# A change to a kernel

A Trainium2 kernel in raw Bass. Each change is traced through the code before it is run; then its result is given, and at the end why.

## The inputs

From the reference program:

~~~python
kernel_name = 'mk_macaron_d1_jaxref_r8_b701f2'
~~~

The reference program's inputs, by name, type and shape:

~~~text
L0_attn_x: float32 [16, 256, 128]
L0_attn_Wq: float32 [128, 512]
L0_attn_Wkv: float32 [128, 128]
L0_attn_Wo: float32 [512, 128]
L0_attn_norm_w: float32 [128]
L0_attn_norm_b: float32 [128]
L0_attn_out_norm_w: float32 [128]
L0_attn_out_norm_b: float32 [128]
L0_ffn_norm1_w: float32 [128]
L0_ffn_norm2_w: float32 [128]
L0_ffn_Wq: float32 [128, 128]
L0_ffn_Wdkv: float32 [64, 128]
L0_ffn_Wuk: float32 [128, 64]
L0_ffn_Wuv: float32 [128, 64]
L0_ffn_Wo: float32 [128, 128]
L0_ffn_ln_g: float32 [64]
L0_ffn_ln_b: float32 [64]
L0_ffn_gate_w: float32 [4, 128]
L0_ffn_gate_b: float32 [4]
L0_ffn_W1: float32 [4, 512, 128]
L0_ffn_b1: float32 [4, 512]
L0_ffn_W2: float32 [4, 128, 512]
L0_ffn_b2: float32 [4, 128]
~~~

## The kernel

This version passes the check below. Parts that the changes do not touch are left out, as marked.

~~~python
from contextlib import ExitStack
import concourse.bass as bass
import numpy as np
from concourse import mybir
F32 = mybir.dt.float32
F32R = mybir.dt.float32r
BF16 = mybir.dt.bfloat16
ALU = mybir.AluOpType
ACT = mybir.ActivationFunctionType
AX = mybir.AxisListType
P = 128
NB, SEQ, D = 16, 256, 128
NT = NB * SEQ // P
# ... lines 14 to 19 stand in the diff
AH, AD = 8, 64
EPS5, EPS6 = 1e-5, 1e-6
BIG = 1e30
GRP = 4
MSCALE = float(MD) ** -0.5
# ... lines 25 to 27 left out
def due(count):
    return max(count, 0) if is_int(count) else count
def value(eng, count):
    return due(count) if is_int(count) else eng.to_reg(count)
def cols(start, size):
    return slice(start, start + size) if is_int(start) else bass.ds(start, size)
def words(view):
    return view.bitcast(F32)
class Tiles:
    pass
def setup_phase(nc, T, A, sem):
    loaded = {name: sem(f"load_{name}") for name in ("x", "small", "w1", "w2")}
    step = sem("setup_step")
    zeroed = sem("setup_zeroed")
    tiles = ExitStack()
    def own(name, shape, dt=F32):
# ... lines 44 to 47 left out
    rows = own("rows", [GR, 2 + 2 * NE])
# ... lines 49 to 51 left out
    small = [
        (T.norm1, A["norm1"]), (T.wdkv, A["wdkv"]), (T.wq, A["wq"]), (T.wq_swap, A["wq_swap"]),
        (T.ln_g, A["ln_g"]), (T.ln_b, A["ln_b"]), (T.wuk, A["wuk"]), (T.wuk_swap, A["wuk_swap"]),
        (T.wuv, A["wuv"]), (T.wo, A["wo"]), (T.cos, A["cos"]), (T.sin, A["sin"]),
        (T.norm2, A["norm2"]), (T.gate, A["gate"]), (T.gate_b, A["gate_b"].to_broadcast([P, NE])),
        (rows, A["gate_sel"]),
        (T.awq, A["awq"]), (T.awk, A["awk"]), (T.awv, A["awv"]), (T.awo, A["awo"]),
# ... lines 59 to 64 stand in the diff
        def _(sp):
            sp.dma_start(T.X[:, :].rearrange("p (t d) -> p t d", d=D),
                         A["x"].rearrange("b (k p) d -> p (b k) d", p=P)).then_inc(loaded["x"], 16)
            sp.dma_start(w1[:, :], A["w1"]).then_inc(loaded["w1"], 16)
            sp.dma_start(w2[:, :], A["w2"]).then_inc(loaded["w2"], 16)
            sp.wait_ge(loaded["x"], 16)
# ... lines 71 to 78 left out
        def _(pool):
# ... lines 80 to 82 left out
            pool.memset(T.neg[:, :, :], 0.0).then_inc(zeroed, 1)
            pool.wait_ge(zeroed, 1)
            for m in (T.ident, T.ident_bf):
                pool.affine_select(out=m[:, :], in_=m[:, :], compare_op=ALU.not_equal, fill=1.0, base=0,
# ... lines 87 to 113 stand in the diff
            dve.tensor_copy(T.b2_rows[:, :], part[:, HID:HID + D])
# ... lines 115 to 130 stand in the diff
        self.bn = sem("mla_bn")
        self.stats = sem("mla_stats")
        self.veps = sem("mla_veps")
        self.rnorm = sem("mla_rnorm")
        self.u = sem("mla_u")
        self.turn = {k: sem(f"mla_{k}_ready") for k, _ in MISC_TURNS}
        self.taken = {k: sem(f"mla_{k}_taken") for k, _ in MISC_TURNS}
# ... lines 138 to 141 left out
        self.latn = sem("mla_latn")
        self.rot = sem("mla_rot")
# ... lines 144 to 150 stand in the diff
        self.mx_done = [sem(f"mla_mx_done{v}") for v in range(MX_BANKS)]
        self.st_full = [sem(f"mla_st_full{s}") for s in range(ST_BANKS)]
        self.exp = [sem(f"mla_exp{s}") for s in range(ST_BANKS)]
# ... lines 154 to 157 left out
def mla_phase(nc, T, S, base):
    tiles = ExitStack()
    with tiles:
        def sb(name, shape, dt=F32):
            return tiles.enter_context(nc.sbuf_tensor(f"mla{base}_{name}", shape, dt))
# ... lines 163 to 175 left out
        latn = sb("latn", [P, KT, LAT])
        latT = sb("latT", [LAT, SEQ])
# ... lines 178 to 185 stand in the diff
        mt_lo = sb("mt_lo", [MH, SEQ], F32R)
        pr = sb("pr", [P, RING, 512])
        ot = sb("ot", [P, 2, GRP, SEQ])
# ... lines 189 to 205 stand in the diff
            here = [(k, i + o) for k, o in MISC_TURNS if ok(i + o)]
            at = [k for k, _ in here].index(kind)
            if at:
                return here[at - 1]
            if is_int(i):
# ... lines 211 to 217 stand in the diff
            pairs = (NB - 3 - first) // 2
            with eng.Fori(0, pairs) as j:
                iteration(j * 2 + first, 1)
                iteration(j * 2 + (first + 1), 0)
            for i in range(2 * pairs + first, NB + 1):
# ... lines 223 to 245 stand in the diff
            def scale_factors(b):
                count0 = value(pool, n(b))
                count1 = value(pool, n(b - 1))
# ... lines 249 to 252 left out
                pool.tensor_scalar(veps[:, 1, :], mv[:, :, 1], 1.0 + EPS6, EPS5 * EPS6,
                                   ALU.mult, ALU.add).then_inc(S.veps, 1)
                pool.wait_ge(S.veps, due(n(b)))
                pool.tensor_tensor(rs[:, :, :], veps[:, :, :], T.neghalf[:, :, 0:KT], ALU.pow).then_inc(S.rnorm, 1)
            def latent_factors(b):
                count0 = value(pool, n(b))
                count1 = value(pool, n(b - 1))
                pool.wait_ge(T.made, 1)
                pool.wait_ge(S.lat_stats, count0)
                pool.wait_ge(S.latn, count1)
# ... lines 263 to 278 stand in the diff
                pool.wait_ge(T.made, 1)
                pool.wait_ge(S.exp[s % ST_BANKS], count0)
# ... lines 281 to 284 left out
                ins = pool.affine_select(out=view, in_=view, compare_op=ALU.is_ge, fill=0.0, base=0,
                                         pattern=[[0, view.shape[1]], [1, P]], channel_multiplier=-1)
                if s % 3 == 2:
                    ins.then_inc(S.masked[s // 3], 1)
            def iteration(i, par):
# ... lines 290 to 302 stand in the diff
        def _(act):
            def copy_out(kind, b, dst, src, func=ACT.Copy, **kw):
                act.wait_ge(S.turn[kind], due(n(b)))
                act.activation(dst, src, func, **kw).then_inc(S.taken[kind], 1)
            def exponentials(b, s):
                act.wait_ge(S.st_full[s % ST_BANKS], due(nu(b, s, ST_BANKS)))
                if s >= RING:
                    act.wait_ge(S.ov_full[(s - RING) // 3], due(n(b)))
# ... lines 311 to 322 stand in the diff
                        act.wait_ge(S.turn["q"], due(n(i + 1)))
                        copy_out("un_t", i + 2, unT[:, :], misc[:, 0:SEQ], scale=T.norm1[:, 0:1])
                    if s == 2 and ok(i - 1):
                        take_products(i - 1, 3, 1 - par)
                    if s == 4 and ok(i + 2):
                        act.wait_ge(S.turn["v"], due(n(i + 1)))
                        copy_out("latent_t", i + 2, latT[:, :], misc[0:LAT, 0:SEQ], ACT.Identity,
# ... lines 330 to 351 stand in the diff
        @block.vector
        def _(dve):
            def row_stats(b):
                for k in range(KT):
                    ins = dve.bn_stats(st6[:, k, :], X[:, cols(b * SEQ + k * D, D)])
                ins.then_inc(S.bn, 1)
                count0 = value(dve, n(b))
                dve.wait_ge(T.made, 1)
                dve.wait_ge(S.bn, count0)
                for k in range(KT):
                    ins = dve.bn_aggr(mv[:, k, :], st6[:, k, :])
                ins.then_inc(S.stats, 1)
            def norm_rows(b):
                dve.wait_ge(S.rnorm, due(n(b)))
                dve.wait_ge(S.turn["un_t"], due(n(b - 1)))
                for k in range(KT):
                    at = cols(b * SEQ + k * D, D)
                    dve.tensor_scalar(U[:, at], X[:, at], mv[:, k, 0:1], rs[:, 0, k:k + 1],
                                      ALU.subtract, ALU.mult)
                    ins = dve.tensor_scalar(un[:, k, :], X[:, at], mv[:, k, 0:1], rs[:, 1, k:k + 1],
                                            ALU.subtract, ALU.mult)
                ins.then_inc(S.u, 1)
            def latent_stats(b):
                dve.wait_ge(S.turn["latent"], due(n(b)))
                dve.tensor_copy(lat[:, :, :], misc[:, 0:KT * LAT].rearrange("p (k c) -> p k c", k=KT))\
                    .then_inc(S.taken["latent"], 1)
                dve.wait_ge(S.taken["latent"], due(n(b)))
# ... lines 379 to 387 left out
            def norm_latents(b):
                dve.wait_ge(S.lat_rnorm, due(n(b)))
                dve.wait_ge(S.turn["latent_t"], due(n(b - 1)))
                for k in range(KT):
                    ins = dve.tensor_scalar(latn[:, k, :], lat[:, k, :], lmv[:, k, 0:1], lrs[:, k:k + 1],
                                            ALU.subtract, ALU.mult)
# ... lines 394 to 400 stand in the diff
            def place_values(b, buf):
                dve.wait_ge(S.taken["v"], due(n(b)))
                dve.wait_ge(S.ov_full[GRP - 1], due(n(b - 2)))
                dve.tensor_copy(va[buf][:, :, :, 0:MD], vst[:, :, :, :]).then_inc(S.va, 1)
            def norm_heads(b, k):
                kind = f"head_t{k}"
                heads = misc[:, :].rearrange("p (h c) -> p h c", c=MW)
                dve.wait_ge(S.turn[kind], due(n(b)))
                dve.reciprocal(rec[:, k, :], heads[:, :, MD]).then_inc(S.recip[k], 1)
                dve.wait_ge(S.recip[k], due(n(b)))
                dve.wait_ge(S.turn["out_t"], due(n(b - 1)))
                dve.tensor_tensor(on[:, k, :, :], heads[:, :, 0:MD],
                                  rec[:, k, :].unsqueeze(2).to_broadcast([P, MH, MD]), ALU.mult)\
                    .then_inc(S.taken[kind], 1)
            def maxima(b, v):
# ... lines 416 to 458 stand in the diff
            def turn(kind, b, buf):
                if kind == "un_t":
                    pe.wait_ge(S.u, due(n(b)))
                    for k in range(KT):
                        ins = pe.transpose(misc[:, k * P:(k + 1) * P], un[:, k, :], T.ident[:, :])
                elif kind == "latent":
                    pe.wait_ge(S.taken["un_t"], due(n(b)))
# ... lines 466 to 475 left out
                elif kind == "k":
                    pe.wait_ge(S.taken["latent_t"], due(n(b)))
# ... lines 478 to 491 left out
                elif kind == "out_t":
                    pe.wait_ge(S.taken["head_t0"], due(n(b)))
                    pe.wait_ge(S.taken["head_t1"], due(n(b)))
# ... lines 495 to 497 left out
                elif kind == "wo":
                    pe.wait_ge(S.taken["out_t"], due(n(b)))
# ... lines 500 to 502 left out
                else:
                    pe.wait_ge(S.mx_done[(SLOTS - 1) % MX_BANKS], due(nu(b, SLOTS - 1, MX_BANKS)))
                    for k in range(KT):
                        ins = pe.transpose(misc[0:MH, k * P:(k + 1) * P], mx[:, k, :], T.ident[:, :])
# ... lines 507 to 513 stand in the diff
                heads = [4 * g + 2 * part, 4 * g + 2 * part + 1] if part < 2 else [4 * g + m for m in range(4)]
                t0 = 0 if part < 2 else P
# ... lines 516 to 537 stand in the diff
            def value_products(b, g, buf):
                if g == 0:
                    pe.wait_ge(S.va, due(n(b)))
# ... lines 541 to 545 left out
                for kt in range(KT):
                    for m in range(GRP):
                        h = 4 * g + m
                        s = 3 * g + (m // 2 if kt == 0 else 2)
                        size = SEQ - kt * P
                        at = (m % 2 if kt == 0 else m) * size
                        ins = pe.matmul(ov[g % 2][MW * m:MW * (m + 1), kt * P:SEQ], va[buf][:, kt, h, :],
                                        pr[:, s % RING, at:at + size], start=(kt == 0), stop=(kt == KT - 1),
                                        skip_group_check=True)
# ... lines 555 to 562 stand in the diff
                            free = value(pe, n(prev[1])) if prev else None
                            if kind == "latent_t":
                                pe.wait_ge(T.made, 1)
                            if prev:
                                pe.wait_ge(S.taken[prev[0]], free)
# ... lines 568 to 577 stand in the diff
                        if ok(i + off):
                            value_products(i + off, g, (par + off) % 2)
            run(pe, iteration)
CT = 4
CN = CT * P
NC = NT // CT
# ... lines 584 to 587 left out
GR = 3 * NE
class MoeSems:
    def __init__(self, sem):
# ... lines 591 to 598 left out
        self.xt = sem("moe_xt")
# ... lines 600 to 615 left out
def moe_phase(nc, T, S, base, out=None):
    tiles = ExitStack()
    with tiles:
        def sb(name, shape, dt=F32):
            return tiles.enter_context(nc.sbuf_tensor(f"moe{base}_{name}", shape, dt))
# ... lines 621 to 645 left out
        X, U = T.X, T.U
        def ok(c):
            return not is_int(c) or 0 <= c < NC
        def n(c):
            return c + (base + 1)
        def m(c, q):
            return (c + base) * (NQ // HR) + (q // HR + 1)
        def run(eng, iteration):
            first = 3 if base == 0 else 1
# ... lines 655 to 663 left out
        def _(sp):
            if out is None:
                return
            rows = out.rearrange("(c b) (k p) d -> c p (b k) d", p=P, b=NB // NC)
            for c in range(NC):
                sp.wait_ge(S.x, n(c))
                sp.dma_start(rows[c], X[:, c * CN:(c + 1) * CN].rearrange("p (t d) -> p t d", d=D))\
                    .then_inc(S.stored, 16)
            sp.wait_ge(S.stored, 16 * NC)
# ... lines 673 to 717 left out
        def _(dve):
# ... lines 719 to 740 left out
            def choose(c):
                def step(k):
# ... lines 743 to 752 left out
                dve.wait_ge(S.pick, step(3))
                dve.tensor_copy(seen[:, :, 1], eq[:, :, 0]).then_inc(S.pick, 1)
                for e in (1, 2):
                    dve.wait_ge(S.pick, step(3 + e))
                    dve.tensor_tensor(seen[:, :, e + 1], seen[:, :, e], eq[:, :, e], ALU.max)\
                        .then_inc(S.pick, 1)
                dve.wait_ge(S.pick, step(6))
# ... lines 760 to 763 left out
            def finish(c):
                dve.wait_ge(S.yt_ready, due(n(c)))
                at = cols(c * CN, CN)
                dve.tensor_tensor(total[:, :], yt[:, :], U[:, at], ALU.add).then_inc(S.sum, 1)
# ... lines 768 to 791 left out
        def _(pe):
# ... lines 793 to 816 left out
            def iteration(i, par):
                for q in range(NQ):
# ... lines 819 to 838 left out
                    if q == 8 and ok(i + 1):
                        c = i + 1
                        pe.wait_ge(S.xt, due(n(c)))
# ... lines 842 to 853 left out
PR4 = 4
PAIRS = AH // 2
# ... lines 856 to 863 stand in the diff
        self.stats = sem("mqa_stats")
        self.sum_eps = sem("mqa_sum_eps")
# ... lines 866 to 868 left out
        self.turn = {k: sem(f"mqa_{k}_ready") for k, _ in MISC_ORDER}
        self.taken = {k: sem(f"mqa_{k}_taken") for k, _ in MISC_ORDER}
# ... lines 871 to 876 left out
        self.mx = [sem(f"mqa_mx{n}") for n in range(2)]
# ... lines 878 to 892 left out
def mqa_phase(nc, T, S):
    tiles = ExitStack()
    with tiles:
        def sb(name, shape, dt=F32):
            return tiles.enter_context(nc.sbuf_tensor(f"mqa_{name}", shape, dt))
# ... lines 898 to 927 left out
        qp = [pb(f"q{n}") for n in range(2)]
        misc = pb("misc")
        block = tiles.enter_context(nc.Block("mqa"))
        X = T.X
        def ok(b):
            return not is_int(b) or 0 <= b < NB
        def n(b):
            return b + 1
        def nh(b, h):
# ... lines 937 to 941 left out
        def before(i, kind):
            here = [(k, i + o) for k, o in MISC_ORDER if ok(i + o)]
            at = [k for k, _ in here].index(kind)
# ... lines 945 to 950 left out
        def run(eng, iteration):
            first = 3
# ... lines 953 to 960 left out
        def take(eng, copy, b, h):
            eng.wait_ge(S.pt_full[h % 2], due(nh(b, h)))
            if h >= PR4:
                eng.wait_ge(S.ov_full[(h - PR4) // 2 % 2], due(np_(b, (h - PR4) // 2)))
            else:
                eng.wait_ge(S.ov_full[(h + AH - PR4) // 2 % 2], due(np_(b - 1, (h + AH - PR4) // 2)))
            copy(pt[:, h % PR4, :, :].rearrange("p t q -> p (t q)"), ptp[:, :]).then_inc(S.pt_sb[h % 2], 1)
        @block.gpsimd
        def _(pool):
# ... lines 970 to 988 left out
            def finish(b):
                pool.wait_ge(S.o_norm, due(n(b)))
                row = lambda t: t[:, :].unsqueeze(1).to_broadcast([P, KT, D])
# ... lines 992 to 995 left out
                at = cols(b * SEQ, SEQ)
# ... lines 997 to 1016 left out
        def _(act):
# ... lines 1018 to 1040 left out
            def iteration(i, par):
                for s in range(AH):
# ... lines 1043 to 1069 left out
                    if s in PAIR_SLOTS:
                        off, p = PAIR_SLOTS[s]
# ... lines 1072 to 1075 left out
        def _(dve):
            def row_stats(b):
                for k in range(KT):
                    ins = dve.bn_stats(st6[:, k, :], X[:, cols(b * SEQ + k * D, D)])
                ins.then_inc(S.bn, 1)
                count0 = value(dve, n(b))
                dve.wait_ge(T.made, 1)
                dve.wait_ge(S.bn, count0)
                for k in range(KT):
                    ins = dve.bn_aggr(mv[:, k, :], st6[:, k, :])
                ins.then_inc(S.stats, 1)
            def norm_rows(b):
                dve.wait_ge(S.rnorm, due(n(b)))
                dve.wait_ge(S.turn["xt"], due(n(b - 1)))
                for k in range(KT):
                    ins = dve.tensor_scalar(xn[:, k, :], X[:, cols(b * SEQ + k * D, D)], mv[:, k, 0:1],
                                            rs[:, k:k + 1], ALU.subtract, ALU.mult)
                ins.then_inc(S.xn, 1)
# ... lines 1094 to 1108 left out
            def out_rows(b):
                dve.wait_ge(S.turn["wo"], due(n(b)))
                dve.tensor_copy(o_sb[:, :, :].rearrange("p k d -> p (k d)"), misc[:, 0:KT * D])\
                    .then_inc(S.taken["wo"], 1)
                dve.wait_ge(S.taken["wo"], due(n(b)))
# ... lines 1114 to 1129 left out
            def iteration(i, par):
                for s in range(AH):
                    if ok(i):
                        maximum(i, s)
                    if s == 3 and ok(i + 1):
# ... lines 1135 to 1137 left out
                        dve.scalar_tensor_tensor(k_lo[buf][:, :], misc[:, 0:SEQ], ASCALE,
                                                 k_hi[buf][:, :].bitcast(F32), op0=ALU.mult, op1=ALU.subtract)\
                            .then_inc(S.taken["kv"], 1)
# ... lines 1141 to 1160 left out
        def _(pe):
            def scores(b, h, buf):
                s = h % 2
                pe.wait_ge(S.q, due(nq(b, h // 2)))
                if h == 0:
                    pe.wait_ge(S.taken["kv"], due(n(b)))
                pe.wait_ge(S.exp[s], due(nh(b, h) - 1))
                for t in range(KT):
# ... lines 1169 to 1171 left out
                    ins = pe.matmul(out, q, k_hi[buf][:, :], start=False, stop=(t == KT - 1),
                                    skip_group_check=True)
                ins.then_inc(S.s_full[s], 1)
            def transposes(b, h):
                s = h % 2
                pe.wait_ge(S.pn[s], due(nh(b, h)))
                pe.wait_ge(S.pt_sb[1 - s], due(nh(b, h - 1) if h else nh(b - 1, AH - 1)))
                for kt in range(KT):
                    for t in range(KT):
                        at = kt * SEQ + t * P
# ... lines 1182 to 1184 left out
            def value_products(b, p, buf):
                for s in range(2):
                    pe.wait_ge(S.pt_sb[s], due(nh(b, 2 * p + s)))
                pe.wait_ge(S.ov_sb[p % 2], due(np_(b, p) - 1))
                for kt in range(KT):
                    for m in range(2):
                        ins = pe.matmul(ovp[p % 2][AD * m:AD * (m + 1), 0:SEQ], vals[buf][:, kt, :],
                                        pt[:, (2 * p + m) % PR4, kt, :], start=(kt == 0), stop=(kt == KT - 1),
                                        skip_group_check=True)
                ins.then_inc(S.ov_full[p % 2], 1)
            def turn(kind, b):
# ... lines 1196 to 1204 left out
                else:
                    for r in range(2):
                        pe.wait_ge(S.ov_sb[r], due(np_(b, PAIRS - 2 + r)))
                    for k in range(KT):
                        for p in range(PAIRS):
                            ins = pe.matmul(misc[:, k * D:(k + 1) * D], oT[:, p, k * P:(k + 1) * P],
                                            T.awo[:, p * D:(p + 1) * D], start=(p == 0), stop=(p == PAIRS - 1))
                return ins
            def iteration(i, par):
# ... lines 1214 to 1221 stand in the diff
                                pe.wait_ge(S.taken[prev[0]], due(n(prev[1])))
                            turn(kind, i + off).then_inc(S.turn[kind], 1)
                    if s in Q_SLOTS and ok(i + 1):
                        b, p = i + 1, Q_SLOTS[s]
                        pe.wait_ge(S.taken["xt"], due(n(b)))
# ... lines 1227 to 1237 left out
                    if s in PAIR_SLOTS:
                        off, p = PAIR_SLOTS[s]
# ... lines 1240 to 1242 left out
def rotary_tables():
    half = MD // 2
    inv_freq = (np.float32(1.0) / np.float32(10000.0) ** (np.arange(half, dtype=np.float32) / np.float32(half)))
    angle = np.arange(SEQ, dtype=np.float32)[:, None] * inv_freq[None, :].astype(np.float32)
# ... lines 1247 to 1259 stand in the diff
        for e in range(NE):
            row = out[part * NE + e]
            row[0] = -1.0 if part > 0 else 0.0
            row[1] = -1.0 if part > 1 else 0.0
# ... lines 1264 to 1291 left out
def build(nc, A, out):
    ctx = ExitStack()
    with ctx:
        def sb(name, shape, dt=F32):
            return ctx.enter_context(nc.sbuf_tensor(name, shape, dt))
        def sem(name):
            return ctx.enter_context(nc.semaphore(name))
        T = Tiles()
        T.made = sem("made")
        T.X = sb("X", [P, NT * D])
        T.U = sb("U", [P, NT * D])
        T.wq, T.wq_swap = sb("wq", [D, P]), sb("wq_swap", [D, P])
        T.wuk, T.wuk_swap = sb("wuk", [LAT, P]), sb("wuk_swap", [LAT, P])
# ... lines 1305 to 1312 stand in the diff
        T.w2_hi, T.w2_lo = sb("w2_hi", [P, NQ * D], F32R), sb("w2_lo", [P, NQ * D], F32R)
        T.gate_rows, T.b2_rows = sb("gate_rows", [GR, NQ * P], BF16), sb("b2_rows", [GR, D], BF16)
        T.awq, T.awk, T.awv = sb("awq", [D, AH * P]), sb("awk", [D, P]), sb("awv", [D, AD])
        T.awo = sb("awo", [P, PAIRS * D])
        T.norm_w, T.norm_b = sb("norm_w", [D, 1]), sb("norm_b", [D, 1])
        T.out_w, T.out_b = sb("out_w", [P, D]), sb("out_b", [P, D])
        T.neghalf = sb("neghalf", [P, 2, KT])
        T.ident, T.ident_bf = sb("ident", [P, P]), sb("ident_bf", [P, P], BF16)
        T.neg = sb("neg", [P, 4, P], BF16)
# ... lines 1322 to 1339 left out
~~~

## The check

Each version is built for the chip and then run in the instruction-level simulator with its race detector on. The run must end, and the outputs must be finite and agree with the reference within bounds. A version can fail by a data race, a semaphore race, a deadlock, NaN or inf, wrong values, a read of memory that it has not written, or a refusal by the build. The simulator fills memory that was never written with NaN and refuses most reads of bytes that still belong to an earlier tile. The race detector takes semaphore waits and drains, with what follows from them, as order. Queue order serves between TensorE's matmuls and transposes, except in the row-tile case below; on another engine it does not order a compute instruction's write after an earlier compute instruction's read, whatever the distance. It also counts as data races, when nothing orders them, two engines on one PSUM bank and 32-partition quadrant, reads included; two matmuls from different row tiles of one tiling mode into one bank and quadrant; and two Pool instructions in which different Q7 cores both read or both write the same 16 partitions, the cores being counted from each operand's start partition. A wait on an engine's compute instruction covers its earlier compute instructions. Most reads of SBUF or PSUM bytes last written under another tensor's name are refused, padding included.

## Change 1, to the kernel above

~~~diff
--- before.py
+++ after.py
@@ -14,6 +14,7 @@
 KT = SEQ // P
 MH, MD = 16, 8
 MW = 32
+HH = MH // 2
 LAT = 64
 NE, HID = 4, 512
 HC = HID // P
@@ -59,6 +60,9 @@
         (T.norm_w, A["norm_w"]), (T.norm_b, A["norm_b"]),
         (T.out_w, A["out_w"].to_broadcast([P, D])), (T.out_b, A["out_b"].to_broadcast([P, D])),
     ]
+    def ones_under_keys(eng, buf):
+        rows = T.stack[buf][4 * MD:4 * MD + 2, :].bitcast(F32).rearrange("p (h c) -> p h c", h=MH)
+        eng.memset(rows[:, :, SEQ:2 * SEQ], 1.0)
     small_count = 16 * (len(small) + 6)
     with tiles, nc.Block("setup") as block:
         @block.sync
@@ -87,27 +91,27 @@
                                    pattern=[[-1, P]], channel_multiplier=1)
             pool.affine_select(out=T.neg[:, :, :], in_=T.neg[:, :, :], compare_op=ALU.is_ge, fill=-BIG, base=0,
                                pattern=[[0, 4], [-1, P]], channel_multiplier=1).then_inc(T.made, 1)
-            for buf in range(2):
-                pool.memset(T.kstack[buf][:, :].bitcast(F32), 0.0).then_inc(zeroed, 1)
-            pool.wait_ge(zeroed, 3)
-            for buf in range(2):
-                pool.memset(T.kstack[buf][4 * MD:4 * MD + 2, :].bitcast(F32), 1.0)
+            pool.memset(T.stack[1][:, :].bitcast(F32), 0.0).then_inc(zeroed, 1)
+            pool.wait_ge(zeroed, 2)
+            ones_under_keys(pool, 1)
         @block.vector
         def _(dve):
+            dve.memset(T.stack[0][:, :].bitcast(F32), 0.0).then_inc(step, 1)
+            dve.wait_ge(step, 1)
+            ones_under_keys(dve, 0)
             for buf in range(2):
-                dve.memset(T.qstack[buf][:, :].bitcast(F32), 0.0)
                 dve.memset(T.va[buf][:, :, :, :], 1.0)
             dve.wait_ge(loaded["small"], small_count)
             dve.tensor_copy(near[:, :], bias[:, :]).then_inc(step, 1)
-            dve.wait_ge(step, 1)
+            dve.wait_ge(step, 2)
             dve.scalar_tensor_tensor(rest[:, :], near[:, :], rows[:, 0:1], bias[:, :], op0=ALU.mult, op1=ALU.add)\
                 .then_inc(step, 1)
-            dve.wait_ge(step, 2)
+            dve.wait_ge(step, 3)
             dve.tensor_copy(near[:, :], rest[:, :]).then_inc(step, 1)
-            dve.wait_ge(step, 3)
+            dve.wait_ge(step, 4)
             dve.scalar_tensor_tensor(part[:, :], near[:, :], rows[:, 1:2], rest[:, :], op0=ALU.mult, op1=ALU.add)\
                 .then_inc(step, 1)
-            dve.wait_ge(step, 4)
+            dve.wait_ge(step, 5)
             for e in range(NE):
                 dve.tensor_scalar(T.gate_rows[:, e * HID:(e + 1) * HID], part[:, 0:HID],
                                   rows[:, 2 + e:3 + e], rows[:, 2 + NE + e:3 + NE + e], ALU.mult, ALU.add)
@@ -115,16 +119,19 @@
             for k, (name, w, hi, lo) in enumerate((("w1", w1, T.w1_hi, T.w1_lo), ("w2", w2, T.w2_hi, T.w2_lo))):
                 dve.wait_ge(loaded[name], 16)
                 dve.tensor_copy(hi[:, :], w[:, :]).then_inc(step, 1)
-                dve.wait_ge(step, 5 + k)
+                dve.wait_ge(step, 6 + k)
                 dve.tensor_tensor(lo[:, :], w[:, :], hi[:, :].bitcast(F32), ALU.subtract)
-MISC_TURNS = [("un_t", 2), ("latent", 2), ("q", 2), ("head_t0", -1), ("latent_t", 2), ("k", 2), ("v", 2),
-              ("head_t1", -1), ("out_t", -1), ("wo", -1), ("max_t", 1)]
-MAX_UNITS = {3: (0, 1), 4: (2, 3), 5: (4, 5), 6: (6, 7), 7: (8, 9), 8: (10, 11)}
+LATENT_MISC = {0: ("un_t", 2), 1: ("latent", 2), 2: ("q", 2), 3: ("head_t0", -1), 4: ("latent_t", 2), 5: ("k", 2),
+              6: ("head_t1", -1), 7: ("out_t", -1), 8: ("max_t", 1), 9: ("v", 2), 11: ("wo", -1)}
+MISC_TURNS = [LATENT_MISC[s] for s in sorted(LATENT_MISC)]
+UNITS = [unit for half in range(2) for unit in
+         [(half * HH + 4 * m, 4, 0) for m in range(2)] + [(half * HH + 2 * m, 2, 1) for m in range(4)]]
+MAX_SLOTS = {0: (0, 1), 1: (2,), 2: (3, 4), 3: (5,), 4: (6, 7), 5: (8, 9), 6: (10,), 7: (11,)}
 VALUE_SLOTS = {1: (-1, 3), 4: (0, 0), 7: (0, 1), 10: (0, 2)}
 SLOTS = 12
 MX_BANKS, ST_BANKS = 2, 3
 RING = 6
-STACK_DMAS = 9 * 16
+STACK_DMAS = 5 * 16
 MAXROW_DMAS = 2 * 16
 class MlaSems:
     def __init__(self, sem):
@@ -144,7 +151,7 @@
         self.hi = sem("mla_hi")
         self.lo = sem("mla_lo")
         self.va = sem("mla_va")
-        self.stack = sem("mla_stack")
+        self.stack = [sem(f"mla_stack{n}") for n in range(2)]
         self.maxrow = sem("mla_maxrow")
         self.mt_hi = sem("mla_mt_hi")
         self.mx_full = [sem(f"mla_mx_full{v}") for v in range(MX_BANKS)]
@@ -178,8 +185,8 @@
         t_cos = sb("t_cos", [P, 2, SEQ])
         t_sin = sb("t_sin", [P, 2, SEQ])
         rot = sb("rot", [P, 2, SEQ])
-        hi = sb("hi", [P, 2, SEQ], F32R)
-        lo = sb("lo", [P, 2, SEQ], F32R)
+        parts = sb("parts", [P, 4, SEQ], F32R)
+        hi, lo = parts[:, 0:3:2, :], parts[:, 1:4:2, :]
         vst = sb("vst", [P, KT, MH, MD])
         mx = sb("mx", [P, KT, MH])
         mt_hi = sb("mt_hi", [MH, SEQ], F32R)
@@ -189,17 +196,25 @@
         rec = sb("rec", [P, KT, MH])
         on = sb("on", [P, KT, MH, MD])
         onT = sb("onT", [D, SEQ])
-        qs, ks, va = T.qstack, T.kstack, T.va
+        va = T.va
         st = [pb(f"st{n}") for n in range(3)]
         mxp = [pb(f"mxp{n}") for n in range(2)]
         ov = [pb(f"ov{n}") for n in range(2)]
         misc = pb("misc")
         block = tiles.enter_context(nc.Block(f"mla{base}"))
         X, U = T.X, T.U
+        def queries(buf, h, first=0, size=SEQ):
+            return T.stack[buf][:, h * 2 * SEQ + first:h * 2 * SEQ + first + size]
+        def keys(buf, h, first=0, size=SEQ):
+            return T.stack[buf][:, (h * 2 + 1) * SEQ + first:(h * 2 + 1) * SEQ + first + size]
+        def query_rows(buf, row, rows, h, heads):
+            return words(T.stack[buf][row:row + rows, :].rearrange("p (h c) -> p h c", h=MH)[:, h:h + heads, 0:SEQ])
         def ok(b):
             return not is_int(b) or 0 <= b < NB
         def n(b):
             return b + (base + 1)
+        def nr(b, which):
+            return (b + base) * 2 + (which + 1)
         def nu(b, unit, banks):
             return (b + base) * (SLOTS // banks) + (unit // banks + 1)
         def before(i, kind):
@@ -211,7 +226,7 @@
                 old = [(k, i - 1 + o) for k, o in MISC_TURNS if ok(i - 1 + o)]
                 return old[-1] if old else None
             return MISC_TURNS[-1][0], i + (MISC_TURNS[-1][1] - 1)
-        first = 3 if base == 0 else 1
+        first = 3
         def run(eng, iteration):
             for i in range(-3, first):
                 iteration(i, i % 2)
@@ -223,23 +238,26 @@
                 iteration(i, i % 2)
         @block.sync
         def _(sp):
+            def stack(b, half, buf):
+                last = (SLOTS // 2) * (half + 1) - 1
+                read = value(sp, nu(b - 2, last, ST_BANKS))
+                passed = value(sp, nu(b - 1, half * SLOTS // 2, MX_BANKS))
+                split = value(sp, nr(b, 1))
+                sp.wait_ge(S.st_full[last % ST_BANKS], read)
+                sp.wait_ge(S.mx_full[0], passed)
+                sp.dma_start(query_rows(buf, 4 * MD, 2, half * HH, HH), query_rows(buf, 4 * MD + 2, 2, half * HH, HH))\
+                    .then_inc(S.stack[half], 16)
+                rows = slice(half * HH * MD, (half + 1) * HH * MD)
+                at = slice(half * HH * 2 * SEQ, (half + 1) * HH * 2 * SEQ)
+                for r, (q, k) in enumerate(((0, 2), (1, 2), (0, 3), (1, 3))):
+                    if r < 2:
+                        sp.wait_ge((S.hi, S.lo)[r], split)
+                    sp.dma_start(words(T.stack[buf][r * MD:(r + 1) * MD, at]), words(parts[rows, q:k + 1:k - q, :]))\
+                        .then_inc(S.stack[half], 16)
             def iteration(i, par):
-                if ok(i + 1):
-                    b, buf = i + 1, 1 - par
-                    sp.wait_ge(S.mt_hi, due(n(b)))
-                    sp.wait_ge(S.taken["max_t"], due(n(b)))
-                    sp.dma_start(words(qs[buf][4 * MD:4 * MD + 1, :]), words(mt_hi[:, :])).then_inc(S.maxrow, 16)
-                    sp.dma_start(words(qs[buf][4 * MD + 1:4 * MD + 2, :]), words(mt_lo[:, :])).then_inc(S.maxrow, 16)
                 if ok(i + 2):
-                    b, buf = i + 2, par
-                    sp.wait_ge(S.hi, due(n(b)))
-                    sp.wait_ge(S.lo, due(n(b)))
-                    sp.wait_ge(S.st_full[(SLOTS - 1) % ST_BANKS], due(nu(b - 2, SLOTS - 1, ST_BANKS)))
-                    for r, (qp, kp) in enumerate(((hi, hi), (lo, hi), (hi, lo), (lo, lo))):
-                        sp.dma_start(words(qs[buf][r * MD:(r + 1) * MD, :]), words(qp[:, 0, :])).then_inc(S.stack, 16)
-                        sp.dma_start(words(ks[buf][r * MD:(r + 1) * MD, :]), words(kp[:, 1, :])).then_inc(S.stack, 16)
-                    sp.dma_start(words(qs[buf][4 * MD:4 * MD + 2, :]), words(ks[buf][4 * MD + 2:4 * MD + 4, :]))\
-                        .then_inc(S.stack, 16)
+                    for half in range(2):
+                        stack(i + 2, half, par)
             run(sp, iteration)
         @block.gpsimd
         def _(pool):
@@ -263,16 +281,17 @@
                 pool.tensor_scalar(lveps[:, :], lmv[:, :, 1], EPS5, None, ALU.add).then_inc(S.lat_veps, 1)
                 pool.wait_ge(S.lat_veps, due(n(b)))
                 pool.tensor_tensor(lrs[:, :], lveps[:, :], T.neghalf[:, 0, 0:KT], ALU.pow).then_inc(S.lat_rnorm, 1)
-            def rotate(b):
-                pool.wait_ge(S.taken["q"], due(n(b)))
-                pool.wait_ge(S.taken["k"], due(n(b)))
-                pool.wait_ge(S.hi, due(n(b - 1)))
-                pool.wait_ge(S.lo, due(n(b - 1)))
-                pool.tensor_tensor(rot[:, :, :], t_cos[:, :, :], t_sin[:, :, :], ALU.add).then_inc(S.rot, 1)
-            def lower(b):
-                pool.wait_ge(S.hi, due(n(b)))
-                pool.wait_ge(S.stack, due(n(b - 1) * STACK_DMAS))
-                pool.tensor_tensor(lo[:, :, :], rot[:, :, :], hi[:, :, :].bitcast(F32),
+            def rotate(b, which):
+                pool.wait_ge(S.taken["qk"[which]], due(n(b)))
+                pool.wait_ge(S.hi, due(nr(b - 1, which)))
+                pool.wait_ge(S.lo, due(nr(b - 1, which)))
+                pool.tensor_tensor(rot[:, which, :], t_cos[:, which, :], t_sin[:, which, :], ALU.add)\
+                    .then_inc(S.rot, 1)
+            def lower(b, which):
+                pool.wait_ge(S.hi, due(nr(b, which)))
+                for half in range(2):
+                    pool.wait_ge(S.stack[half], due(n(b - 1) * STACK_DMAS))
+                pool.tensor_tensor(lo[:, which, :], rot[:, which, :], hi[:, which, :].bitcast(F32),
                                    ALU.subtract).then_inc(S.lo, 1)
             def causal(b, s):
                 count0 = value(pool, nu(b, s, ST_BANKS))
@@ -290,13 +309,13 @@
                 for s in range(SLOTS):
                     if ok(i):
                         causal(i, s)
-                    if s == 2 and ok(i + 2):
+                    if s == 1 and ok(i + 2):
                         latent_factors(i + 2)
-                    if s == 6 and ok(i + 2):
-                        rotate(i + 2)
-                    if s == 8 and ok(i + 2):
-                        lower(i + 2)
-                    if s == 10 and ok(i + 3):
+                    if s in (2, 5) and ok(i + 2):
+                        rotate(i + 2, (2, 5).index(s))
+                    if s in (4, 6) and ok(i + 2):
+                        lower(i + 2, (4, 6).index(s))
+                    if s == 8 and ok(i + 3):
                         scale_factors(i + 3)
             run(pool, iteration)
         @block.scalar
@@ -311,12 +330,21 @@
                 else:
                     act.wait_ge(S.ov_full[(s + SLOTS - RING) // 3], due(n(b - 1)))
                 act.activation(pr[:, s % RING, :], st[s % 3][:, :], ACT.Exp, scale=MSCALE).then_inc(S.exp[s % ST_BANKS], 1)
+            def upper(b, which):
+                act.wait_ge(S.rot, due(nr(b, which)))
+                for half in range(2):
+                    act.wait_ge(S.stack[half], due(n(b - 1) * STACK_DMAS))
+                act.activation(hi[:, which, :], rot[:, which, :], ACT.Copy).then_inc(S.hi, 1)
             def take_products(b, g, par):
                 act.wait_ge(S.ov_full[g], due(n(b)))
                 act.wait_ge(S.turn["head_t1"], due(n(b - 1) if g == GRP - 1 else n(b - 2)))
                 act.activation(ot[:, par, g, :], ov[g % 2][:, 0:SEQ], ACT.Copy).then_inc(S.ov_taken[g], 1)
             def iteration(i, par):
                 for s in range(SLOTS):
+                    if s == 8 and ok(i + 1):
+                        act.wait_ge(S.turn["max_t"], due(n(i + 1)))
+                        act.wait_ge(S.maxrow, due(n(i) * MAXROW_DMAS))
+                        act.activation(mt_hi[:, :], misc[0:MH, 0:SEQ], ACT.Copy).then_inc(S.mt_hi, 1)
                     if ok(i):
                         exponentials(i, s)
                     if s == 0 and ok(i + 2):
@@ -330,22 +358,21 @@
                                  scale=T.ln_g[:, 0:1], bias=T.ln_b[:, 0:1])
                     if s == 5 and ok(i):
                         take_products(i, 0, par)
-                    if s == 6 and ok(i + 2):
+                    if s == 7 and ok(i - 1):
+                        act.wait_ge(S.turn["wo"], due(n(i - 2)))
+                        copy_out("out_t", i - 1, onT[:, :], misc[:, 0:SEQ])
+                    if s in (3, 6) and ok(i + 2):
+                        upper(i + 2, (3, 6).index(s))
+                    if s == 9 and ok(i + 1):
+                        b, buf = i + 1, 1 - par
+                        act.wait_ge(S.taken["max_t"], due(n(b)))
+                        act.dma_start(query_rows(buf, 4 * MD, 1, 0, MH), words(mt_hi[:, :])).then_inc(S.maxrow, 16)
+                        act.dma_start(query_rows(buf, 4 * MD + 1, 1, 0, MH), words(mt_lo[:, :])).then_inc(S.maxrow, 16)
+                    if s == 9 and ok(i + 2):
                         act.wait_ge(S.va, due(n(i + 1)))
                         copy_out("v", i + 2, vst[:, :, :, :].rearrange("p k h d -> p (k h d)"), misc[:, 0:SEQ])
-                    if s == 7 and ok(i + 2):
-                        act.wait_ge(S.rot, due(n(i + 2)))
-                        act.wait_ge(S.stack, due(n(i + 1) * STACK_DMAS))
-                        act.activation(hi[:, :, :], rot[:, :, :], ACT.Copy).then_inc(S.hi, 1)
                     if s == 8 and ok(i):
                         take_products(i, 1, par)
-                    if s == 8 and ok(i - 1):
-                        act.wait_ge(S.turn["wo"], due(n(i - 2)))
-                        copy_out("out_t", i - 1, onT[:, :], misc[:, 0:SEQ])
-                    if s == 10 and ok(i + 1):
-                        act.wait_ge(S.turn["max_t"], due(n(i + 1)))
-                        act.wait_ge(S.maxrow, due(n(i) * MAXROW_DMAS))
-                        act.activation(mt_hi[:, :], misc[0:MH, 0:SEQ], ACT.Copy).then_inc(S.mt_hi, 1)
                     if s == 11 and ok(i):
                         take_products(i, 2, par)
             run(act, iteration)
@@ -394,7 +421,7 @@
                 ins.then_inc(S.latn, 1)
             def rotary_products(kind, which, b):
                 dve.wait_ge(S.turn[kind], due(n(b)))
-                dve.wait_ge(S.rot, due(n(b - 1)))
+                dve.wait_ge(S.rot, due(nr(b - 1, which)))
                 dve.tensor_tensor(t_cos[:, which, :], misc[:, 0:SEQ], T.cos[:, :], ALU.mult)
                 dve.tensor_tensor(t_sin[:, which, :], misc[:, SEQ:2 * SEQ], T.sin[:, :], ALU.mult)\
                     .then_inc(S.taken[kind], 1)
@@ -416,43 +443,43 @@
                 dve.wait_ge(S.mx_full[v % MX_BANKS], due(nu(b, v, MX_BANKS)))
                 if v == 0:
                     dve.wait_ge(S.turn["max_t"], due(n(b - 1)))
-                nh = 4 if v < 4 else 2
-                out = mx[:, 0, 4 * v:4 * v + 4] if v < 4 else mx[:, 1, 2 * (v - 4):2 * (v - 4) + 2]
-                dve.tensor_reduce(out, mxp[v % 2][:, :].rearrange("p (h k) -> p h k", h=nh), AX.X, ALU.max,
+                h, nh, t = UNITS[v]
+                dve.tensor_reduce(mx[:, t, h:h + nh], mxp[v % 2][:, :].rearrange("p (h k) -> p h k", h=nh), AX.X, ALU.max,
                                   negate=True).then_inc(S.mx_done[v % MX_BANKS], 1)
             def iteration(i, par):
                 for s in range(SLOTS):
+                    if s == 0 and ok(i + 3):
+                        row_stats(i + 3)
                     if s == 1 and ok(i + 2):
                         latent_stats(i + 2)
                     if s == 2 and ok(i + 2):
                         rotary_products("q", 0, i + 2)
-                        norm_latents(i + 2)
-                    if s == 2 and ok(i + 1):
+                    if s == 7 and ok(i + 1):
                         place_values(i + 1, 1 - par)
                     if s == 3 and ok(i - 1):
                         norm_heads(i - 1, 0)
+                    if s == 3 and ok(i + 2):
+                        norm_latents(i + 2)
                     if s == 5 and ok(i + 2):
                         rotary_products("k", 1, i + 2)
-                    if s == 7 and ok(i - 1):
+                    if s == 6 and ok(i - 1):
                         norm_heads(i - 1, 1)
-                    if s == 9 and ok(i - 1):
-                        b = i - 1
-                        dve.wait_ge(S.turn["wo"], due(n(b)))
-                        at = cols(b * SEQ, SEQ)
-                        dve.tensor_tensor(U[:, at], misc[:, 0:SEQ], U[:, at], ALU.add).then_inc(S.taken["wo"], 1)
-                    if s == 10 and ok(i + 1):
+                    if s == 8 and ok(i + 1):
                         b = i + 1
                         dve.wait_ge(S.mt_hi, due(n(b)))
                         dve.wait_ge(S.maxrow, due(n(b - 1) * MAXROW_DMAS))
                         dve.tensor_tensor(mt_lo[:, :], misc[0:MH, 0:SEQ], mt_hi[:, :].bitcast(F32),
                                           ALU.subtract).then_inc(S.taken["max_t"], 1)
+                    if s == 10 and ok(i + 3):
+                        norm_rows(i + 3)
+                    if s == 11 and ok(i - 1):
+                        b = i - 1
+                        dve.wait_ge(S.turn["wo"], due(n(b)))
+                        at = cols(b * SEQ, SEQ)
+                        dve.tensor_tensor(U[:, at], misc[:, 0:SEQ], U[:, at], ALU.add).then_inc(S.taken["wo"], 1)
                     if ok(i + 1):
-                        for v in MAX_UNITS.get(s, ()):
+                        for v in MAX_SLOTS.get(s, ()):
                             maxima(i + 1, v)
-                    if s == 9 and ok(i + 3):
-                        row_stats(i + 3)
-                    if s == 11 and ok(i + 3):
-                        norm_rows(i + 3)
             run(dve, iteration)
         @block.tensor
         def _(pe):
@@ -507,7 +534,8 @@
                 return ins
             def transposed_scores(b, s, buf):
                 if s == 0:
-                    pe.wait_ge(S.stack, due(n(b) * STACK_DMAS))
+                    for half in range(2):
+                        pe.wait_ge(S.stack[half], due(n(b) * STACK_DMAS))
                     pe.wait_ge(S.maxrow, due(n(b) * MAXROW_DMAS))
                 pe.wait_ge(S.exp[s % ST_BANKS], due(nu(b, s, ST_BANKS) - 1))
                 g, part = divmod(s, 3)
@@ -516,22 +544,19 @@
                 size = SEQ - t0
                 for m, h in enumerate(heads):
                     ins = pe.matmul(st[s % 3][:, m * size:(m + 1) * size],
-                                    ks[buf][:, h * SEQ + t0:h * SEQ + t0 + P],
-                                    qs[buf][:, h * SEQ + t0:(h + 1) * SEQ],
+                                    keys(buf, h, t0, P), queries(buf, h, t0, size),
                                     start=(m == 0), stop=(m == len(heads) - 1), skip_group_check=True)
                 ins.then_inc(S.st_full[s % ST_BANKS], 1)
             def plain_scores(b, v, buf):
-                if v == 0:
-                    pe.wait_ge(S.stack, due(n(b) * STACK_DMAS))
+                h, nh, t = UNITS[v]
+                if v % (SLOTS // 2) == 0:
+                    pe.wait_ge(S.stack[h // HH], due(n(b) * STACK_DMAS))
                 pe.wait_ge(S.mx_done[v % MX_BANKS], due(nu(b, v, MX_BANKS) - 1))
                 bank = mxp[v % 2]
-                t, heads = (0, range(4 * v, 4 * v + 4)) if v < 4 else (1, range(2 * v - 8, 2 * v - 6))
                 size = (t + 1) * P
-                for m, h in enumerate(heads):
-                    pe.matmul(bank[:, m * size:(m + 1) * size], qs[buf][:, h * SEQ + t * P:h * SEQ + (t + 1) * P],
-                              ks[buf][:, h * SEQ:h * SEQ + size], start=(m == 0), stop=False,
-                              skip_group_check=True)
-                nh = len(heads)
+                for m in range(nh):
+                    pe.matmul(bank[:, m * size:(m + 1) * size], queries(buf, h + m, t * P, P),
+                              keys(buf, h + m, 0, size), start=(m == 0), stop=False, skip_group_check=True)
                 pe.matmul(bank[:, :].rearrange("p (h k) -> p h k", h=nh)[:, :, size - P:size], T.ident_bf[:, :],
                           T.neg[:, 0:nh, :], start=False, stop=True, skip_group_check=True)\
                     .then_inc(S.mx_full[v % MX_BANKS], 1)
@@ -555,8 +580,10 @@
                 ins.then_inc(S.ov_full[g], 1)
             def iteration(i, par):
                 for s in range(SLOTS):
-                    if s < len(MISC_TURNS):
-                        kind, off = MISC_TURNS[s]
+                    if ok(i):
+                        transposed_scores(i, s, par)
+                    if s in LATENT_MISC:
+                        kind, off = LATENT_MISC[s]
                         if ok(i + off):
                             prev = before(i, kind)
                             turned = value(pe, n(i + off))
@@ -568,10 +595,8 @@
                             if kind == "latent_t":
                                 pe.wait_ge(S.latn, turned)
                             turn(kind, i + off, (par + off) % 2).then_inc(S.turn[kind], 1)
-                    if ok(i):
-                        transposed_scores(i, s, par)
                     if ok(i + 1):
-                        for v in MAX_UNITS.get(s, ()):
+                        for v in MAX_SLOTS.get(s, ()):
                             plain_scores(i + 1, v, 1 - par)
                     if s in VALUE_SLOTS:
                         off, g = VALUE_SLOTS[s]
@@ -856,8 +881,8 @@
 PT_LAG = 2
 Q_SLOTS = {3: 0, 5: 1, 6: 2, 7: 3}
 PAIR_SLOTS = {4: (0, 0), 6: (0, 1), 0: (-1, 2), 2: (-1, 3)}
-MISC_SLOTS = {0: ("xt", 1), 2: ("kv", 1), 4: ("wo", -1)}
-MISC_ORDER = [MISC_SLOTS[s] for s in sorted(MISC_SLOTS)]
+MULTI_MISC = {0: ("xt", 1), 2: ("kv", 1), 4: ("wo", -1)}
+MISC_ORDER = [MULTI_MISC[s] for s in sorted(MULTI_MISC)]
 class MqaSems:
     def __init__(self, sem):
         self.bn = sem("mqa_bn")
@@ -1214,8 +1239,8 @@
                 for s in range(AH):
                     if ok(i):
                         scores(i, s, par)
-                    if s in MISC_SLOTS:
-                        kind, off = MISC_SLOTS[s]
+                    if s in MULTI_MISC:
+                        kind, off = MULTI_MISC[s]
                         if ok(i + off):
                             prev = before(i, kind)
                             if prev:
@@ -1247,13 +1272,14 @@
     cos, sin = np.cos(angle).T, np.sin(angle).T
     cos8 = np.concatenate([cos, cos])
     sin8 = np.concatenate([-sin, sin])
-    return (np.ascontiguousarray(np.repeat(cos8, MH, axis=0), dtype=np.float32),
-            np.ascontiguousarray(np.repeat(sin8, MH, axis=0), dtype=np.float32))
+    rows = lambda a: np.ascontiguousarray(np.tile(np.repeat(a, HH, axis=0), (2, 1)), dtype=np.float32)
+    return rows(cos8), rows(sin8)
 def by_dim(w, swap=False):
     w = w.reshape(MH, MD, w.shape[1])
     if swap:
         w = np.concatenate([w[:, MD // 2:], w[:, :MD // 2]], axis=1)
-    return np.ascontiguousarray(w.transpose(2, 1, 0).reshape(w.shape[2], MH * MD))
+    w = w.reshape(2, HH, MD, w.shape[2])
+    return np.ascontiguousarray(w.transpose(3, 0, 2, 1).reshape(w.shape[3], MH * MD))
 def gate_rows_select():
     out = np.zeros((GR, 2 + 2 * NE), np.float32)
     for part in range(3):
@@ -1305,8 +1331,7 @@
         T.wuv, T.wo, T.wdkv = sb("wuv", [LAT, D]), sb("wo", [D, D]), sb("wdkv", [D, LAT])
         T.cos, T.sin = sb("cos", [P, SEQ]), sb("sin", [P, SEQ])
         T.norm1, T.ln_g, T.ln_b = sb("norm1", [D, 1]), sb("ln_g", [LAT, 1]), sb("ln_b", [LAT, 1])
-        T.qstack = [sb(f"qstack{n}", [P, MH * SEQ], F32R) for n in range(2)]
-        T.kstack = [sb(f"kstack{n}", [P, MH * SEQ], F32R) for n in range(2)]
+        T.stack = [sb(f"stack{n}", [P, MH * 2 * SEQ], F32R) for n in range(2)]
         T.va = [sb(f"va{n}", [P, KT, MH, MW]) for n in range(2)]
         T.norm2, T.gate, T.gate_b = sb("norm2", [D, 1]), sb("gate", [D, NE]), sb("gate_b", [P, NE])
         T.w1_hi, T.w1_lo = sb("w1_hi", [D, NQ * P], F32R), sb("w1_lo", [D, NQ * P], F32R)
~~~

### Trace

1. Hunks in order.
 - `HH = 8` is new.
 - `ones_under_keys` is new. Setup memsets of `T.stack` move partly to the vector engine, and the `zeroed` and `step` counts shift.
 - New `LATENT_MISC`, `UNITS`, `MAX_SLOTS`; `STACK_DMAS` is 80, with one `S.stack` semaphore per half.
 - `parts` replaces `hi` and `lo` storage; `queries`, `keys`, `query_rows` and `nr` are new; `first = 3`.
 - SP gets `stack(b, half, buf)`. The max-row DMAs move to ACT.
 - Pool `rotate` and `lower`, and ACT `upper`, run separately for q and k.
 - Vector slots move. On PE, scores come before the misc turn.
 - `MISC_SLOTS` becomes `MULTI_MISC`.
 - Rotary tables and `by_dim` are reordered.
 - `T.stack` replaces `qstack` and `kstack`.

2. Setup. Does every byte of `stack` get written, in order? The vector memset of `stack[0]` raises `step` to 1, then `wait_ge(step, 1)`, then ones go into rows 32–33, key columns. Pool raises `zeroed` from 1 to 2, then `wait_ge(zeroed, 2)`. That wait matters on Pool: the full memset gives partitions 32–33 to core 2, while the ones memset counts cores from start partition 32. It is present. The later `step` values run 2, 3, 4, 5, then `6 + k`, each equal to the increments issued before it. Rows 34–127 stay zero.

3. Space: two stacks of 8192 words are 64 KiB, as the four of 16 KiB were; `parts` is 4 KiB, as `hi` plus `lo` were. No growth.

4. Layout. `by_dim` gives partition half·64 + d·8 + hh. The cos rows are repeated 8 times per d and tiled twice, so they match. In `parts`, 0 is q hi, 1 q lo, 2 k hi, 3 k lo. The slices are 0:3:2, 1:3:1, 0:4:3 and 1:4:2, giving the pairs (0,2), (1,2), (0,3), (1,3): all four products. The source flattens as d, hh, which, column: 64·2·256 = 32768. The destination is 8 rows of 4096, at column hh·512 + which·256 from the half's start. `queries` reads at h·512 and `keys` at h·512 + 256. Values agree.

5. Operand legality. Partitions stay in dim 0 on both sides of the DMAs. The source has 64 partitions against 8 destination rows, and a middle step for three of the four pairs. The former copies also had unequal shapes (128×256 to 8×4096); the new one adds one level. Whether the builder balances that level is not shown, so it stays a residual doubt, not a finding.

6. `UNITS`: half 0 is (0,4,0), (4,4,0), (0,2,1), (2,2,1), (4,2,1), (6,2,1); half 1 adds 8. Sizes are 4·128 and 2·256, both 512 fp32, one bank. `mx[:, t, h:h + nh]` covers 16 heads for both t. `MAX_SLOTS` lists 0..11 once, ascending, the same on PE and vector.

7. SP against readers of the buffer. For half 0, `last` is 5 and the wait is `st_full[2] >= (b-2)*4+2`. Units 0–5 are groups 0 and 1, heads 0–7: exactly the overwritten columns. For half 1, `last` is 11 and the count +4. Those scores waited for `maxrow`, so the old max-row write is also before the zeroing copy. First trip, b = 0, base 0: −6 becomes 0 and passes; b = 2 waits 2 and 4.

8. Can the zero copy's +16 for batch b satisfy a wait meant for b−1? It is issued before the waits on `hi` and `lo`. But SP first waits `mx_full[0]` for unit 0 or 6 of b−1, and `plain_scores` at v = 0 or 6 waited `S.stack[h // HH]` at n(b−1)·80. So all five DMAs of b−1 are complete before any increment of b. Waits by `upper`, `lower` and `transposed_scores` at n(b−1)·80 are therefore unambiguous. The Trainium skill's DMA page warns that two DMAs sharing a semaphore fill each other's count; here only the full total is awaited.

9. `parts` reuse. `upper` and `lower` wait both halves of b−1. The DMAs of b wait `hi` and `lo` at `nr(b, 1)` = 2b+2 before pairs that read them; r = 0 needs only the hi planes, r = 1 waits `S.lo`, and r = 2, 3 follow. `lower(b-1)` reading `hi` is covered because SP had waited `lo`.

10. `rot`, `t_cos`. `rotate(b, which)` waits `taken` of q or k and `hi`, `lo` at `nr(b-1, which)`; `rotary_products` waits `S.rot` at `nr(b-1, which)`. `lower` reads `rot` after `S.hi`, which ACT raised after `S.rot`. Pool order rotate 0, lower 0, rotate 1, lower 1 gives counts 2b+1, 2b+2.

11. Max rows on ACT. `mt_hi` is copied at slot 8 after turn `max_t` and `maxrow` of the previous batch. The vector engine waits `mt_hi` before reading `misc`, so the two never share the bank at once. ACT waits `taken["max_t"]` before both DMAs, covering `mt_lo` and its own `mt_hi`. All plain scores of that batch are done by then, because `max_t` waited unit 11, and both halves' zero copies completed before units 0 and 6. `transposed_scores` at s = 0 awaits 32 per batch.

12. `misc` order: un_t, latent, q, head_t0, latent_t, k, head_t1, out_t, max_t, v, wo. Each waits `taken` of its predecessor; in the loop un_t waits ("wo", i−2), as offset −1 in iteration i−1 gives. `v` is consumed by ACT at 9 after `va(i+1)`, which the vector engine raises at 7. `wo` follows the taken `v`.

13. Deadlock, middle trip i = 5.
 - PE slot 0 needs `maxrow(5)`, from ACT in iteration 4, slot 9.
 - Plain unit 6 at slot 4 needs `stack[1]` of 6. SP issues it after unit 11 of batch 4 and plain unit 6 of 5, both in PE's iteration 4.
 - ACT slot 3 `upper` needs Pool slot 2, which needs vector slot 2, which needs PE slot 2.
 - latent_t at 4 needs `latn` from vector slot 3, fed by Pool slot 1.
 - ACT slot 6 needs Pool slot 5, which needs `taken["k"]` from vector slot 5.
 - ACT slot 8 opens on PE slot 8, whose scores need only unit 5's exponential, and on vector maxima 11 at slot 7.
 - Vector slot 10 needs Pool slot 8, which needs exponential 8, and that comes after `mt_hi`.
 Every edge points earlier.

14. Moved statistics. `row_stats` at slot 0 overwrites `st6` and `mv` after `norm_rows` of the previous batch at slot 10. `norm_rows` waited `rnorm`, downstream of `bn_aggr`, and the new `bn_aggr` waits `S.bn`, which covers earlier vector instructions. `norm_rows(i+3)` waits un_t of i+2, issued at slot 0.

15. Ends. The loop covers 3..12, then 13..16 with parities alternating; `ok` guards the edges. For the second phase the first waits use counts already reached in the first.

16. Weighing. No printed line leaves an access unordered or a wait unmet. The riskiest new access is the early zero copy into query rows 32–33 of half a stack. It closes by `sp.wait_ge(S.st_full[last % ST_BANKS], read)` for the bytes and `sp.wait_ge(S.mx_full[0], passed)` for the count. The forecast is a pass; the leftover doubt is the builder's acceptance of the reshaping DMA in step 5.

Verdict before the run: it passes the check (chance of passing: 75 in 100).

### Result

The version passed the check.

## Why change 1 passed

A near version failed with a data race:

~~~text
PsumBankConflict: PSUM bank conflict (core 0): PE WRITE(mla16_misc) and the earlier Activation READ(mla16_misc) both use PSUM bank 7, partitions 0-31, and nothing orders them: the earlier instruction is Activation instruction #1175 and engine PE is only synchronized with Activation instructions through #1172.
Prior Instruction I-10123 : ACT Activation wait:S[mla_v_ready]>=19 out=[dt.float32@mla16_vst_set:[[256, 128], [1, 256]]] in=[dt.float32@mla16_misc_set:[[512, 128], [1, 256]], 0, 1, 0] func=ActivationFunctionType.Copy  update:S[mla_v_taken]++1
[cut]
~~~

From that version to this one:

~~~diff
--- before.py
+++ after.py
@@ -227,5 +227,5 @@
                 return old[-1] if old else None
             return MISC_TURNS[-1][0], i + (MISC_TURNS[-1][1] - 1)
-        first = 3 if base == 0 else 1
+        first = 3
         def run(eng, iteration):
             for i in range(-3, first):
~~~

The fragile place is the handover of the `misc` bank from one iteration to the next in the second phase (base 16).

The change moves `wo`, offset −1, to the end of `MISC_TURNS`; before, `max_t`, offset 1, stood last. For a symbolic `i`, `before` takes that last entry as predecessor without testing `ok`: `return MISC_TURNS[-1][0], i + (MISC_TURNS[-1][1] - 1)`, so `un_t` waits for `wo` of batch i−2.

Iteration 0 issues no `wo`, since batch −1 fails `ok`. Its last turn is `v` for batch 2, which ACT reads at n(2) = 2 + 17 = 19. With `first = 1` the Fori loop starts at i = 1 and `un_t` waits for `wo` at n(−1) = 16, the first phase's total, already reached. The message names that ACT read, `S[mla_v_ready]>=19`. Its PE write is likely the `un_t` transpose for batch 3; its line is cut.

With `first = 3` trips 1 and 2 are unrolled, and `return old[-1] if old else None` gives ("v", 2) at i = 1, a wait for 19. From i = 2 the predecessor really is `wo` of batch i−2, so the loop from 3 is right.

The rule comes from the check and the message; the PSUM page calls such a pair a collision on trn2. The old order with `first = 1` was safe there: `max_t` of batch 1 does run in iteration 0.

The trace in hindsight. The forecast was right. The step nearest the cause is 12: in the loop `un_t` waits for ("wo", i−2), "as offset −1 in iteration i−1 gives". That holds for the loop from i = 3, where step 15 puts it. But the trace never asks why the second phase may no longer start the loop at 1, although step 1 lists `first = 3`. At i = 1 the true predecessor is `v` of batch 2 at count 19. Step 15's "counts already reached" passes close by: such a count, 16 for `wo`, is what left the near version unprotected.

The pass settles step 5's doubt about the builder accepting the reshaping DMA. No other step gave a finding.

To carry over. When a reordered turn list puts an entry with a negative offset last, check that the predecessor the symbolic loop assumes was really issued before the first looped trip, in each phase; a count carried over from an earlier phase can let the wait pass.
